# A change to a kernel

A Trainium2 kernel in raw Bass. Each change is traced through the code before it is run; then its result is given, and at the end why.

## The inputs

The reference program's inputs, by name, type and shape:

~~~text
x: float32 [64, 64, 128]
ctx_1024: float32 [64, 64, 128]
mask_Bx1x1xS2_bf1: bool [64, 1, 1, 64]
g_xattn: float32 [2]
g_ffn: float32 [2]
L0_xattn_Wq: float32 [128, 128]
L0_xattn_bq: float32 [128]
L0_xattn_Wqa: float32 [128, 16]
L0_xattn_bqa: float32 [16]
L0_xattn_Wk: float32 [128, 128]
L0_xattn_bk: float32 [128]
L0_xattn_Wka: float32 [128, 16]
L0_xattn_bka: float32 [16]
L0_xattn_Wv: float32 [128, 128]
L0_xattn_bv: float32 [128]
L0_xattn_Wt: float32 [128, 128]
L0_xattn_bt: float32 [128]
L0_xattn_Wp: float32 [128, 128]
L0_xattn_bp: float32 [128]
L0_ffn_W_router: float32 [128, 8]
L0_ffn_b_router: float32 [8]
L0_ffn_W1: float32 [8, 128, 512]
L0_ffn_b1: float32 [8, 512]
L0_ffn_W2: float32 [8, 512, 128]
L0_ffn_b2: float32 [8, 128]
L1_xattn_Wq: float32 [128, 128]
L1_xattn_Wk: float32 [128, 128]
L1_xattn_Wv: float32 [128, 128]
L1_xattn_Wo: float32 [128, 128]
L1_ffn_router_w: float32 [8, 128]
L1_ffn_w1: float32 [8, 128, 512]
L1_ffn_w2: float32 [8, 512, 128]
~~~

## The kernel

This version passes the check below. Parts that the changes do not touch are left out, as marked.

~~~python
from contextlib import ExitStack
import concourse.bass as bass
from concourse import mybir
ALU = mybir.AluOpType
ACT = mybir.ActivationFunctionType
F32 = mybir.dt.float32
F16 = mybir.dt.float16
U32 = mybir.dt.uint32
I32 = mybir.dt.int32
U8 = mybir.dt.uint8
AX = mybir.AxisListType.X
ds = bass.ds
P = 128
D = 128
SEQ = 64
NB = 64
NTOK = NB * SEQ
NT = NTOK // P
CT_TILES = 4
CHUNK = CT_TILES * P
NC = NTOK // CHUNK
NP = NC // 2
CB = CHUNK // SEQ
H, DH = 16, 8
HP = H // 2
HG = 4
E, FF, TOPK = 8, 512, 2
# ... lines 28 to 49 left out
def bc(ap, axis, n):
    shape = list(ap.shape)
    shape.insert(axis, n)
    return ap.unsqueeze(axis).broadcast_to(shape)
def build(nc, A, out):
    ctx = ExitStack()
    with ctx:
        def sb(name, shape, dt=F32):
            return ctx.enter_context(nc.sbuf_tensor(name, shape, dt))
        def sem(name):
            return ctx.enter_context(nc.semaphore(name))
# ... lines 61 to 66 left out
        XN = sb("XN", [P, NT, D])
        W = sb("W", [P, 11, D])
        wq, wqT, wk, wkT, wv, wtT, wp, wq1T, wk1T, wv1T, wo1T = (W[:, i, :] for i in range(11))
        wa = sb("wa", [P, 2, H])
# ... lines 71 to 80 left out
        ident = sb("ident", [P, P])
        ident16 = sb("ident16", [P, P], F16)
        tri16 = sb("tri16", [P, P], F16)
        ones16 = sb("ones16", [P, P], F16)
        hmask = sb("hmask", [P, H])
# ... lines 86 to 106 left out
        sel16 = sb("sel16", [P, NT, E], F16)
        cum16 = sb("cum16", [P, E], F16)
# ... lines 109 to 115 left out
        pack = sb("pack", [P, 2, CT_TILES, TOPK, ROW16], F16)
        turn = sb("turn", [1, XS_LEAD])
        zrow = sb("zrow", [P, ROW16], F16)
# ... lines 119 to 139 left out
        mask16 = sb("mask16", [NT, P], F16)
        mask_bias = sb("mask_bias", [P, NT])
        w1h = sb("w1h", [P, E * FF], F16)
        w1l = sb("w1l", [P, E * FF], F16)
# ... lines 144 to 146 left out
        def at(kb, shape, dt=F32):
            size = {F32: 4, U32: 4, F16: 2}[dt]
            n = 1
            for s in shape:
                n *= s
            a = int(kb * 256)
            assert a + n * size // 4 <= WORK // 4, (kb, shape)
            v = work[:, a:a + n * size // 4]
            if dt is not F32:
                v = v.bitcast(dt)
            names = "abcdef"[:len(shape)]
            if len(shape) > 1:
                v = v.rearrange(f"p ({' '.join(names)}) -> p {' '.join(names)}",
                                **{k: s for k, s in zip(names[1:], shape[1:])})
            return v
# ... lines 162 to 166 left out
        w2blk = at(24, [NT, 2, H])
# ... lines 168 to 170 left out
        gp = at(76, [NB, H])
# ... lines 172 to 181 left out
        kb16 = at(84, [H])
# ... lines 183 to 185 left out
        smx = at(84.75, [H])
# ... lines 187 to 190 left out
        padt = at(94, [E, 2, ROW16], F16)
        b2b = at(104, [E * D])
        xin = at(0, [XS_LEAD, 2, ROW16], F16)
        xgT = at(8.25, [2, 2, TILE], F16)
        hid = at(10.25, [2, FC, TILE])
        yrow = at(18.5, [XS_LEAD, 2, D])
        yc = at(44, [4, CT_TILES, TOPK, D])
# ... lines 198 to 215 stand in the diff
        k16 = at(28, [NC, 2, CHUNK], F16)
        pack_more = at(4, [2, CT_TILES, TOPK, ROW16], F16)
        w1raw1 = w2[:, 3 * HG * CHUNK // 2:3 * HG * CHUNK // 2 + 2 * FF].rearrange("p (u n) -> p u n", u=2)
        pexp = XN[:, NT // 2:NT, :].rearrange("p (u t) d -> p u (t d)", u=2)
        PS = ctx.enter_context(nc.psum_tensor("PS", [P, 8, 512], F32))
# ... lines 221 to 246 left out
        zero, filled = sem("zero"), sem("filled")
# ... lines 248 to 257 left out
        before = [0, rounds[0]]
# ... lines 259 to 265 left out
        ones_in = sem("ones_in")
        qk_in = [sem(f"qk_in{u}") for u in range(2)]
        qm_in = [sem(f"qm_in{u}") for u in range(2)]
# ... lines 269 to 279 stand in the diff
        y_spare = [w1h[:, u * 2 * YCOLS:(u + 1) * 2 * YCOLS].bitcast(F32) for u in range(2)]
        y_spare.append(w1l[:, 2 * YCOLS:4 * YCOLS].bitcast(F32))
        y_spare.append(XN[:, NT - YCOLS // D:NT, :].rearrange("p t d -> p (t d)"))
# ... lines 283 to 301 left out
        def tiles(c):
            return slice(c * CT_TILES, (c + 1) * CT_TILES)
        def cols(c):
            return slice(c * CHUNK, (c + 1) * CHUNK)
        def pair(p):
            return slice(2 * p * CT_TILES, (2 * p + 2) * CT_TILES)
        def group(l, p):
            return pair(p) if l == 0 or p < NP - 1 else tiles(p + NP - 1)
        def group_of(l, c):
            return c // 2 if l == 0 or c < NC - 2 else c - NP + 1
# ... lines 312 to 338 left out
        CT_BANK, CT_PREV = (2, 3, 2, 3, 3, 3, 3, 3), (None, None, 0, 1, 3, 4, 5, 6)
        V_BANK, V_PREV = (5, 4, 5, 4, 4, 5, 4, 5), (None, None, 0, 1, 3, None, 4, 5)
        DE, DEE = D + E, D + 2 * E
# ... lines 342 to 348 stand in the diff
        RANK0, TOTAL0 = 320, 384
        def attended_ps(c):
            return banks(2 * (c % 2), 1024).rearrange("p (b n) -> p b n", b=2)[:, :, 0:2 * DEE]\
# ... lines 352 to 354 left out
        def chunk_at(g, lead):
            k, rest = divmod(g - lead, CT_TILES)
            return k if rest == 0 and 0 <= k < NC else None
        GROUPS = (NP, NP + 1)
# ... lines 359 to 362 left out
        def route_at(step, g):
            return [k for k, at_ in enumerate(ROUTE[step]) if at_ == g]
        def max_stored(engine):
            for term in range(2):
                diag = nmax_dram[term].rearrange("j b n -> (j b) n")[0:HG * HG:HG + 1, :]
                engine.dma_start(diag, nmaxT[64 * term:64 * term + 64, :]).then_inc(n_out, 16)
# ... lines 369 to 376 stand in the diff
            def then(ins):
                n[0] += 1
                ins.then_inc(pool_step, 1)
                pool.wait_ge(pool_step, n[0])
            g = nc.gpsimd
            g.memset(ident[:], 0.0)
# ... lines 383 to 390 left out
            for t in (ident, ident16):
# ... lines 392 to 395 left out
            then(g.affine_select(out=hmask[:], in_=hmask[:], compare_op=ALU.is_ge, fill=0.0, base=0,
                                 pattern=[[-DH, H]], channel_multiplier=1))
            g.affine_select(out=hmask[:], in_=hmask[:], compare_op=ALU.is_ge, fill=0.0, base=DH - 1,
                            pattern=[[DH, H]], channel_multiplier=-1)
# ... lines 400 to 410 left out
            g.memset(zrow[:], 0.0).then_inc(zero, 1)
# ... lines 412 to 423 left out
            def scatter(l, c, parts=range(CT_TILES), terms=range(TOPK)):
                pool.wait_ge(pack_lo, l * NC + c + 1)
                if 1 in terms:
                    pool.wait_ge(rt[l]["packed"], c + 1)
                pool.wait_ge(rt[l]["ranked"], group_of(l, c) + 1)
                for s in parts:
                    for k in terms:
                        T = c * CT_TILES + s
                        g.indirect_dma_start(xs[l], bass.IndirectOffsetOnAxis(adr_i[:, k, T:T + 1], 0),
                                             pack_of(l, c)[:, s, k, :].bitcast(U32), None)\
                            .then_inc(scat[l][SCAT[l][c]], 16)
            def experts(l):
                def step(i, q):
                    pool.wait_ge(ff["yrow"][q % 2], (i + before[l]) * (XS_LEAD // 2) + q // 2 + 1)
                    g.tensor_tensor(turn[:, q:q + 1], lane[0:1, :], lane[0:1, :], ALU.mult).then_inc(ff["turn"][0], 1)
# ... lines 439 to 444 left out
            g.tensor_copy(X[:, :, D:DE], bc(crow_lg, 1, NT))
            for e in range(E):
                pool.wait_ge(xn_done, e + 1)
                g.tensor_tensor(X[:, tiles(e), 0:D], X[:, tiles(e), 0:D], bc(crow, 1, CT_TILES), ALU.add).then_inc(x_plus, 1)
# ... lines 449 to 452 left out
            for c in range(NC):
                for k in range(TOPK):
                    scatter(0, c, terms=(k,))
            experts(0)
            for c in range(NC):
# ... lines 458 to 476 stand in the diff
            def head_gathered(q):
                for u in range(2):
                    g.indirect_dma_start(xin[:, q, u, :].bitcast(U32), None, xs[1][0:FIX0, :],
# ... lines 480 to 499 left out
        def _(sp):
            def parts_store(which, c, parts16, s_):
                for third, part in enumerate(QK_PARTS[which]):
# ... lines 503 to 521 left out
            sp.wait_ge(zero, 1)
            sp.dma_start(nmax_dram.rearrange("t j b n -> (t j b n)").rearrange("(p m n) -> p m n", p=P, m=2),
                         bc(zrow[:, 0:D * 2], 1, 2)).then_inc(filled, 16)
# ... lines 525 to 562 left out
            sp.dma_start(q3[96:97, :, :, :].rearrange("p u r n -> p (u r n)").rearrange("p (m n) -> p m n", n=P),
                         bc(ones16[0:1, :], 1, 2 * HG * CHUNK // P)).then_inc(ones_in, 16)
            sp.dma_start(k3[96:104, :, :, :].rearrange("p u r n -> p (u r n)").rearrange("p (m n) -> p m n", n=P),
                         bc(ones16[0:8, :], 1, 3 * HG * CHUNK // P)).then_inc(ones_in, 16)
            sp.wait_ge(mask_rows, 1)
            sp.dma_start(mask_dram, mask16[:]).then_inc(mask_out, 16)
            def blocks(dst, which, c, s_):
                for j in range(HG):
                    sp.dma_start(dst[j:QK_ROWS:HG, c % 2, j, :, :], qk_dram[which][c, j:QK_ROWS:HG]).then_inc(s_, 16)
            def load(c):
# ... lines 573 to 576 left out
                if c >= 3:
                    sp.wait_ge(st_ps, CT_TILES * (c - 2))
# ... lines 579 to 582 left out
                sp.dma_start(kmask[96:97, u, :, :, :].rearrange("o j r n -> o (j r) n"),
                             row.broadcast_to([1, H, CHUNK])).then_inc(qk_in[u], 16)
            def load_blocks(c):
                sp.wait_ge(q_blank, c % 2 + 1)
                if c >= 2:
                    sp.wait_ge(st_ps, CT_TILES * (c - 1))
                blocks(qmask, 0, c, qm_in[c % 2])
            def load_max(c):
# ... lines 591 to 593 left out
                if c >= 2:
                    sp.wait_ge(st_ps, CT_TILES * (c - 1))
# ... lines 596 to 623 left out
            sp.wait_ge(st_ps, NT)
# ... lines 625 to 638 left out
        def _(pe):
            t = nc.tensor
            def mm(o, lhsT, rhs, start=True, stop=True):
                return t.matmul(o, lhsT, rhs, start=start, stop=stop, skip_group_check=True)
# ... lines 643 to 650 left out
            mm(PS[:, 5, D:D + 1], wa32[:, 0, :, :].rearrange("p j h -> p (j h)"), bcol[:, 0:1]).then_inc(fold_ps, 1)
            def q_logits(c):
# ... lines 653 to 655 left out
                mm(PS[j:j + 32, 6 + c // 4, :], wqqa, xnT[:, cols(c)]).then_inc(soft["logits"], 1)
# ... lines 657 to 689 left out
            def pool_(r, a):
# ... lines 691 to 701 left out
                mm(PS[:, 4 + a, :], w, xp[:, a * 512:(a + 1) * 512]).then_inc(soft["projected"], 1)
# ... lines 703 to 716 left out
            def values(c):
# ... lines 718 to 720 left out
                mm(PS[:, V_BANK[c], :], wv, ctT[:, cols(c)]).then_inc(v_ps, 1)
# ... lines 722 to 734 left out
            def route_rank(l, p):
# ... lines 736 to 744 left out
                mm(o, tri16[:], sel, start=False).then_inc(rt[l]["rank"], 1)
            def route_total(l):
                pe.wait_ge(rt[l]["count"], GROUPS[l])
                mm(PS[:, BANK_RANK[l], TOTAL0:TOTAL0 + E], ones16[:], cum16[:]).then_inc(rt[l]["rank"], 1)
            def key_parts(c):
# ... lines 750 to 752 left out
                mm(PS[:, BANK_K[c % 2], :], wk1T, ctT[:, cols(c)]).then_inc(qk_ps, 1)
            for step, m, n in ORDER:
# ... lines 755 to 761 left out
                elif step == "weights":
                    weights_transposed(m, n)
                elif step == "pool":
                    pool_(m, n)
                elif step == "keys":
                    keys(m)
                elif step == "key_logits":
                    key_logits(m)
                elif step == "fold":
                    (fold_transposed, fold_router)[m]()
                elif step == "choose":
                    route_rank(0, m)
                elif step == "values":
                    values(m)
                elif step == "attend":
                    attended(m)
            def experts(l):
# ... lines 779 to 783 left out
                def gather(i, q):
# ... lines 785 to 790 left out
                    o = PS[:, v, 0:TILE].bitcast(F16).rearrange("p (h u n) -> p h u n", h=2, u=2)
# ... lines 792 to 795 left out
                def up(i, q, e):
# ... lines 797 to 799 left out
                    for c in range(FC):
                        o = PF[:, (2 + 2 * v) * 512 + c * TILE:(2 + 2 * v) * 512 + (c + 1) * TILE]
                        for k, (w, h) in enumerate(((w1h, 0), (w1h, 1), (w1l, 0))):
                            ins = mm(o, w[:, ds(e * FF + c * P, P)], xgT[:, v, h, :], start=k == 0, stop=k == 2)
                    ins.then_inc(f["up"][v], 1)
                def down(i, q, e):
# ... lines 806 to 808 left out
                    for u in range(2):
                        for c in range(FC):
                            ins = mm(PS[:, 6 + v, u * D:(u + 1) * D], hid[:, v, c, u * P:(u + 1) * P],
# ... lines 812 to 815 left out
                def round_(i, first, last):
                    for q in range(XS_LEAD):
# ... lines 818 to 821 left out
                        elif not last:
# ... lines 823 to 826 left out
                        elif not first:
# ... lines 828 to 839 left out
            t.transpose(PS[:, 4, 0:NT], mask_f[:], ident[0:NT, 0:NT]).then_inc(mask_T, 1)
            def query_transposed(c):
# ... lines 842 to 844 left out
                for s in range(CT_TILES):
                    ins = t.transpose(PS[:, BANK_X3[c % 2], s * P:(s + 1) * P], XN[:, c * CT_TILES + s, :], ident[:])
                ins.then_inc(x3t_ps, 1)
            def query_projected(c):
# ... lines 849 to 851 left out
                mm(PS[:, BANK_Q[c % 2], :], wq1T, xnT1[:, c % 2, :]).then_inc(qk_ps, 1)
                for s in range(CT_TILES):
                    T = c * CT_TILES + s
                    ins = mm(PS[:, BANK_LG, T * E:(T + 1) * E], xnT1[:, c % 2, s * P:(s + 1) * P], wrc[:, 1, :])
# ... lines 856 to 862 left out
            for p in range(NP - 1):
                query(p)
            def scores(T):
# ... lines 866 to 870 left out
                for b in range(2):
                    q_ = slice(s * P + b * SEQ, s * P + (b + 1) * SEQ)
                    for r in range(HG):
                        ins = mm(PF[b * SEQ:(b + 1) * SEQ, r * 256:(r + 1) * 256], q3[0:97, c % 2, r, q_],
                                 kmask[0:97, c % 2, :, r, q_])
                ins.then_inc(s_ps, 1)
            def scores_by_key(T):
                c, s = T // CT_TILES, T % CT_TILES
                if s == 0:
                    pe.wait_ge(qm_in[c % 2], 16 * HG * (c // 2 + 1))
                    pe.wait_ge(n_in, 16 * (c + 1))
                if T >= 1:
                    pe.wait_ge(p_done, T)
                for b in range(2):
                    q_ = slice(s * P + b * SEQ, s * P + (b + 1) * SEQ)
                    for r in range(HG):
                        ins = mm(PF[b * SEQ:(b + 1) * SEQ, 1024 + r * 256:1024 + (r + 1) * 256],
                                 k3[0:104, c % 3, r, q_], qmask[0:104, c % 2, :, r, q_])
# ... lines 889 to 912 stand in the diff
                    pe.wait_ge(x3_done, T)
                mm(PS[:, 6, 0:DE], oT[:, T % 2, :], wox[:]).then_inc(o_ps, 1)
            for g in range(G0, G1):
# ... lines 916 to 928 stand in the diff
                    project_heads(g - 4)
                k = chunk_at(g, 3 - LEAD)
                if k is not None:
# ... lines 932 to 935 left out
                    t.transpose(PS[:, 7, 0:P // 2].bitcast(F16), nmax16.rearrange("p k n -> p (k n)"), ident16[:])\
                        .then_inc(nT_ps, 1)
                k = chunk_at(g, -2)
                if k is not None:
                    pe.wait_ge(nT_sb, k + 1)
                    for s in range(CT_TILES):
                        T = k * CT_TILES + s
# ... lines 943 to 949 stand in the diff
        @block.scalar
        def _(act):
            a = nc.scalar
            act.wait_ge(w_in, 16 * NW)
            a.activation(gt[:], g4[:], ACT.Tanh).then_inc(gates, 1)
            def load(c):
                act.wait_ge(xt_ps, c + 1)
                a.activation(xnT[:, cols(c)], PS[:, XT_BANK[c], :], ACT.Copy).then_inc(xt_done, 1)
                act.wait_ge(c_ps, c + 1)
                a.activation(ctT[:, cols(c)], PS[:, CT_BANK[c], :], ACT.Copy).then_inc(c_done, 1)
            def fold_copied():
                act.wait_ge(fold_ps, 2)
                a.activation(foldT.rearrange("p i d -> p (i d)"), PS[:, 4, :], ACT.Copy).then_inc(gates, 1)
            def route_high(l, c):
# ... lines 964 to 966 left out
                a.activation(pack_of(l, c)[:, :, 0, 0:D], XN[:, slots(l, c), :], ACT.Copy).then_inc(pack_hi, 1)
            def route_copy(l, c):
                act.wait_ge(pack_lo, l * NC + c + 1)
                a.activation(pack_of(l, c)[:, :, 1, 0:2 * D], pack_of(l, c)[:, :, 0, 0:2 * D], ACT.Copy).then_inc(rt[l]["packed"], 1)
            def route_exp(l, p):
                act.wait_ge(gap, l * NP + p + 1)
                a.activation(wexp[:, group(l, p)], wdif[:, group(l, p)], ACT.Exp).then_inc(gap_exp, 1)
            for step, m, n in ORDER:
                half = slice(n * 512, (n + 1) * 512)
                if step == "load":
                    load(m)
                elif step == "exp":
                    act.wait_ge(soft["shifted"], 2 * m + n + 1)
                    a.activation(se[:, half], sl[:, half], ACT.Exp, scale=float(DH) ** -0.5).then_inc(soft["exp"], 1)
                elif step == "pooled":
                    act.wait_ge(soft["pooled"], 2 * m + n + 1)
                    a.activation(xp[:, half], PS[:, 2 + n, :], ACT.Copy).then_inc(soft["pooled_sb"], 1)
                elif step == "keys":
                    act.wait_ge(gsem["ps"], m + 1)
                    act.wait_ge(consts, 2)
                    a.activation(g32[:, m * NB // 2:(m + 1) * NB // 2, 0:H], PS[:, 2 + m, :].rearrange("p (b h) -> p b h", h=H),
                                 ACT.Copy).then_inc(gsem["sb"], 1)
                elif step == "fold" and m == 0:
                    fold_copied()
                elif step == "keyparts":
                    for c in (2 * m, 2 * m + 1):
                        act.wait_ge(qk_ps, c + 1)
                        act.wait_ge(soft["head_prod"], 4)
                        a.activation(k16[:, c, 0, :], PS[:, BANK_K[c % 2], :], ACT.Copy).then_inc(qk_hi, 1)
                elif step == "choose":
# ... lines 997 to 999 left out
                elif step == "rows":
# ... lines 1001 to 1023 left out
            a.activation(mask_bias[:], PS[:, 4, 0:NT], ACT.Copy).then_inc(mask_sb, 1)
            act.wait_ge(ff["stored"][XS_LEAD - 1], STORED * rounds[0])
            def blanked(m, s_):
                a.activation(m.rearrange("p j r n -> p (j r n)").rearrange("p (m n) -> p m n", n=2 * D),
                             bc(zrow[:, 0:2 * D], 1, HG * HG * CHUNK // (2 * D)), ACT.Copy).then_inc(s_, 1)
# ... lines 1029 to 1032 left out
            for p in range(NP):
                for c in (2 * p, 2 * p + 1):
# ... lines 1035 to 1037 left out
                    a.activation(xnT1[:, c % 2, :], PS[:, BANK_X3[c % 2], :], ACT.Copy).then_inc(x3t_sb, 1)
                for c in (2 * p, 2 * p + 1):
                    act.wait_ge(qk_ps, NC + c + 1)
                    a.activation(q16[c][:, 0, :], PS[:, BANK_Q[c % 2], :], ACT.Copy, scale=QK_SCALE[0])\
                        .then_inc(qk_hi, 1)
            act.wait_ge(mask_sb, 1)
            for g in range(G0, G1):
                T = g
# ... lines 1046 to 1068 stand in the diff
                    if k >= 1:
                        act.wait_ge(n_out, 32 * k)
                    a.activation(nmaxT, PS[:, 7, 0:P // 2].bitcast(F16), ACT.Copy).then_inc(nT_sb, 1)
# ... lines 1072 to 1075 left out
                k = chunk_at(g, -2)
                if k is not None:
                    act.wait_ge(v9_ps, k + 1)
                    act.wait_ge(blank, 1)
                    if k >= 2:
# ... lines 1081 to 1087 stand in the diff
                        act.wait_ge(q_blank, 1)
                        act.wait_ge(n_out, 32)
                        max_loaded(act, 0)
# ... lines 1091 to 1101 left out
        def _(dve):
            n = [0]
            v_ = nc.vector
            def link(ins):
                n[0] += 1
                ins.then_inc(dve_step, 1)
                dve.wait_ge(dve_step, n[0])
            def tt(o, x, y, op):
                return v_.tensor_tensor(o, x, y, op)
            def norm_scale(t):
# ... lines 1112 to 1121 left out
                link(v_.tensor_scalar(y.bitcast(I32), z.bitcast(I32), -1.0, float(0x5F3759DF), ALU.mult, ALU.add))
                for _ in range(3):
                    link(v_.scalar_tensor_tensor(out=z, in0=y, scalar=-0.5, in1=y, op0=ALU.mult, op1=ALU.mult))
                    link(tt(z, z, x, ALU.mult))
                    link(v_.scalar_tensor_tensor(out=y, in0=z, scalar=1.5, in1=y, op0=ALU.add, op1=ALU.mult))
            def norm_rows(t, slot, done):
                for s in range(t.stop - t.start):
                    T = t.start + s
                    ins = v_.tensor_scalar(XN[:, slot + s, :], X[:, T, 0:D], mv[:, T, 0:1], rstd[:, T:T + 1],
                                           ALU.subtract, ALU.mult)
                    if s % CT_TILES == CT_TILES - 1:
                        ins.then_inc(done, 1)
            def norm(t, slot, done):
                norm_scale(t)
                tt(std[:, t], nwt[:, 0, 0:t.stop - t.start], rstd[:, t], ALU.mult)
                norm_rows(t, slot, done)
            def split_w1(l, raw, e):
                dve.wait_ge(w1_in[l][e % 2], 16 * (e // 2 + 1))
                o = slice(e * FF, (e + 1) * FF)
                link(v_.tensor_scalar(w1h[:, o], raw[:, e % 2, :], WSCALE, None, ALU.mult))
                v_.scalar_tensor_tensor(out=w1l[:, o], in0=raw[:, e % 2, :], scalar=WSCALE, in1=w1h[:, o],
                                        op0=ALU.mult, op1=ALU.subtract).then_inc(w1_lo[l], 1)
            def load(c):
# ... lines 1145 to 1149 left out
                if c == 0:
                    dve.wait_ge(w_in, 16 * NW)
                    dve.wait_ge(consts, 1)
                    v_.tensor_copy(wa32[:, :, :, 0:H], bc(wa[:], 2, 4)).then_inc(fold_in, 1)
                    v_.tensor_scalar(centre, ident[:], 1 / D, None, ALU.subtract)
# ... lines 1155 to 1157 left out
                    v_.tensor_copy(wqqa[:, 0:H], PS[:, 4, 0:H])
                    v_.tensor_scalar(wtp[:, 0:D], PS[:, 4, D:2 * D], gt[:, 0:1], None, ALU.mult)
                    v_.tensor_scalar(wqp[:, 0:D], PS[:, 4, 2 * D:3 * D], gt[:, 0:1], None, ALU.mult)
                    v_.tensor_copy(wrc[:].rearrange("p l e -> p (l e)"), PS[:, 5, 2 * D:2 * D + 2 * E])
                    v_.tensor_scalar(wka_bk, wa32[:, 1, 0, :], bcol[:, 1:2], None, ALU.mult)
                    link(tt(crow, PS[:, 5, 0:D], bpb[:], ALU.add))
                    v_.tensor_scalar(crow, crow, gt[:, 0:1], None, ALU.mult)
# ... lines 1165 to 1174 left out
            def shift(r, a):
                half = slice(a * 512, (a + 1) * 512)
                g3 = sl[:, half].rearrange("p (g l) -> p g l", l=SEQ)
# ... lines 1178 to 1182 left out
                else:
                    dve.wait_ge(soft["logits"], NC + a + 1)
                    link(tt(g3, PS[:, 6 + a, :].rearrange("p (g l) -> p g l", l=SEQ),
                            bc(kb16[:, a * CB:(a + 1) * CB], 2, SEQ), ALU.add))
                link(v_.tensor_reduce(mx, g3, AX, ALU.max))
                tt(g3, g3, bc(mx, 2, SEQ), ALU.subtract).then_inc(soft["shifted"], 1)
            def weights(r, a):
                e3 = se[:, a * 512:(a + 1) * 512].rearrange("p (g l) -> p g l", l=SEQ)
                g_ = slice(a * CB, (a + 1) * CB)
                dve.wait_ge(soft["exp"], 2 * r + a + 1)
                link(v_.tensor_reduce(ssum[:, g_], e3, AX, ALU.add))
                link(v_.reciprocal(srec[:, g_], ssum[:, g_]))
                tt(e3, e3, bc(srec[:, g_], 2, SEQ), ALU.mult).then_inc(soft["weights"], 1)
            def weight_blocks(r, a):
                dve.wait_ge(soft["wT"], 2 * r + a + 1)
                dve.wait_ge(consts, 2)
                for hb in range(2):
                    ph = slice(hb * 64, hb * 64 + 64)
                    o = w2blk.rearrange("p (a j s) b h -> p a s j b h", a=2, j=4)[ph, a, :, :, hb, :]
                    i_ = PS[ph, a, :].rearrange("p (s j h) -> p s j h", s=4, j=4)[:, :, :, 0:H]
                    ins = v_.tensor_copy(o, i_)
                ins.then_inc(soft["blocks"], 1)
            def heads(r, a):
                dst, bias = ((pq, bcol[:, 0:1]), (pkv, bcol[:, 1:2]))[r]
                b_ = slice(a * NB // 2, (a + 1) * NB // 2)
                dve.wait_ge(soft["projected"], 2 * r + a + 1)
                p3 = prod.rearrange("p (b h) -> p b h", h=H)[:, b_, :]
                link(tt(p3, PS[:, 4 + a, :].rearrange("p (b h) -> p b h", h=H), bc(hmask[:], 1, NB // 2), ALU.mult))
# ... lines 1211 to 1213 left out
                if r == 0:
                    tt(gp[:, b_, :], bc(wa[:, 1, :], 1, NB // 2), bc(pq[:, b_], 2, H), ALU.mult).then_inc(gsem["moving"], 1)
# ... lines 1216 to 1218 left out
            def scaled_values(c):
# ... lines 1220 to 1222 left out
                v_.scalar_tensor_tensor(out=uT[:, c % 2, :].rearrange("p (b l) -> p b l", l=SEQ),
                                        in0=PS[:, V_BANK[c], :].rearrange("p (b l) -> p b l", l=SEQ),
                                        scalar=bcol[:, 2:3], in1=bc(pkv[:, c * CB:(c + 1) * CB], 2, SEQ),
                                        op0=ALU.add, op1=ALU.mult).then_inc(u_done, 1)
# ... lines 1227 to 1244 left out
            def route_choose(l, p):
# ... lines 1246 to 1256 left out
                tt(wdif[:, t], rmax[:, 2, t], rmax[:, 0, t], ALU.subtract).then_inc(gap, 1)
# ... lines 1258 to 1262 left out
            def route_rows(l, p):
# ... lines 1264 to 1266 left out
                tt(a_, PS[:, BANK_RANK[l], RANK0:RANK0 + width(t) * E].rearrange("p (s e) -> p s e", e=E),
                   bc(expert_row[:], 1, width(t)), ALU.add).then_inc(rt[l]["rank_read"], 1)
# ... lines 1269 to 1281 left out
            def route_weights(l, p):
                t = group(l, p)
                dve.wait_ge(gap_exp, l * NP + p + 1)
# ... lines 1285 to 1289 left out
            def route_table(l):
# ... lines 1291 to 1305 left out
                def count(B, at_, o_er, o_row, m):
# ... lines 1307 to 1309 left out
                    if o_row is not None:
                        link(tt(B, B, bc(jump[:], 1, m), ALU.mult))
# ... lines 1312 to 1317 left out
                else:
# ... lines 1319 to 1322 left out
                    link(v_.tensor_scalar(alt, er, float(P), float(FIX0), ALU.mult, ALU.add))
                    link(tt(alt, alt, row, ALU.subtract))
                    link(tt(alt, alt, er2, ALU.mult))
# ... lines 1326 to 1336 left out
            for step, m, a in ORDER:
                if step == "load":
                    load(m)
                elif step == "logits":
                    shift(m, a)
                elif step == "weights":
                    weights(m, a)
                elif step == "pool":
                    weight_blocks(m, a)
                elif step == "heads":
                    heads(m, a)
                elif step == "keys":
                    key_bias(m)
                elif step == "split":
                    split_w1(0, w1raw, m)
                elif step == "fold" and m == 1:
                    fold_logits()
                elif step == "table":
                    route_table(0)
                elif step == "route":
                    norm_scale(pair(m))
                elif step == "keyparts":
                    for c in (2 * m, 2 * m + 1):
                        dve.wait_ge(qk_hi, c + 1)
                        tt(k16[:, c, 1, :], PS[:, BANK_K[c % 2], :], k16[:, c, 0, :], ALU.subtract)\
                            .then_inc(qk_lo, 1)
                elif step == "choose":
# ... lines 1364 to 1366 left out
                elif step == "rows":
# ... lines 1368 to 1371 left out
                elif step == "scale":
                    scaled_values(m)
                elif step == "add":
                    residual(m)
            def parts_of_projection(c):
                dve.wait_ge(qk_hi, NC + c + 1)
                v_.scalar_tensor_tensor(out=q16[c][:, 1, :], in0=PS[:, BANK_Q[c % 2], :],
                                        scalar=QK_SCALE[0], in1=q16[c][:, 0, :],
                                        op0=ALU.mult, op1=ALU.subtract).then_inc(qk_lo, 1)
            def experts(l):
                f, i0 = ff, before[l]
                def parts(i, q):
# ... lines 1384 to 1386 left out
                    v_.tensor_copy(xgT[:, v, :, :].rearrange("p h n -> p (h n)"), PS[:, v, 0:TILE].bitcast(F16))\
                        .then_inc(f["xT_sb"][v], 1)
                def result(i, q):
# ... lines 1390 to 1395 left out
                    if l == 0:
                        e = dve.value_load(eidx_i[0:1, l, ds(i * XS_LEAD + q, 1)], min_val=0, max_val=E - 1)
                        tt(yrow[:, q, :, :], y, bc(b2b[:, ds(e * D, D)], 1, 2), ALU.add).then_inc(f["biased"][0], 1)
                        dve.wait_ge(f["biased"][0], i * XS_LEAD + q + 1)
                        y = yrow[:, q, :, :]
                    for u in range(2):
                        w = xin[:, q, u, :].bitcast(F32)[:, D + 1:D + 2]
                        ins = v_.tensor_scalar(yrow[:, q, u, :], y[:, u, :], w, None, ALU.mult)
                    ins.then_inc(f["yrow"][v], 1)
                def round_(i, first, last):
                    for q in range(XS_LEAD):
                        if q < XS_LEAD - 1:
                            parts(i, q + 1)
                        elif not last:
# ... lines 1410 to 1412 left out
                        elif not first:
# ... lines 1414 to 1436 left out
            link(v_.tensor_copy(mask_f[:], mask_u8[:]))
            v_.tensor_scalar(mask16[:], mask_f[:], -1.0, -MASKED, ALU.add, ALU.mult)
            link(v_.tensor_scalar(mask_f[:], mask_f[:], -1.0, None, ALU.add))
# ... lines 1440 to 1449 stand in the diff
                    combine(0, c)
                dve.wait_ge(x_ff[0], 2 * p + 2)
                norm(pair(p), pair(p).start, xn3)
# ... lines 1453 to 1455 left out
            for g in range(G0, G1):
                k = g + LEAD - 1
                if k in (0, 1):
                    parts_of_projection(NC - 2 + k)
# ... lines 1460 to 1493 stand in the diff
                    dve.wait_ge(s_ps, T + 1)
                    v_.tensor_reduce(rmaxq[:, c % 2, s, :], banks(0, 1024).rearrange("p (h k) -> p h k", h=H),
                                     AX, ALU.max).then_inc(s_max, 1)
                    if s == CT_TILES - 1:
# ... lines 1498 to 1500 left out
                        link(v_.tensor_scalar(nmax.rearrange("p (j r s) -> p s r j", j=HG, r=HG),
                                              rmaxq[:, c % 2, :, :].rearrange("p s (r j) -> p s r j", r=HG),
                                              -1.0, None, ALU.mult))
                        link(v_.tensor_copy(nmax16[:, 0, :], nmax))
                        tt(nmax16[:, 1, :], nmax, nmax16[:, 0, :], ALU.subtract).then_inc(n_ready, 1)
# ... lines 1506 to 1518 left out
                k = chunk_at(g, 3)
# ... lines 1520 to 1522 left out
                if k is not None:
# ... lines 1524 to 1528 left out
_OUT = ((NB, SEQ, D), "float32")
def kernel(**inputs):
# ... lines 1531 to 1534 left out
    col = lambda a: a.reshape(D, 1)
    def by_group(a):
        z = np.zeros((4, 32), a.dtype)
        z[:, :H] = a
# ... lines 1539 to 1545 stand in the diff
        "g": np.concatenate([v["g_xattn"], v["g_ffn"]]).reshape(1, 4),
        "W": np.stack([v["L0_xattn_Wq"], v["L0_xattn_Wq"].T, v["L0_xattn_Wk"], v["L0_xattn_Wk"].T, v["L0_xattn_Wv"],
                       v["L0_xattn_Wt"].T, v["L0_xattn_Wp"], by_lane(v["L1_xattn_Wq"].T), by_lane(v["L1_xattn_Wk"].T),
                       v["L1_xattn_Wv"].T, wo]),
# ... lines 1550 to 1553 left out
        "bp": v["L0_xattn_bp"].reshape(1, D), "br": v["L0_ffn_b_router"].reshape(1, E),
        "b1": v["L0_ffn_b1"].reshape(E, FC, P).transpose(2, 0, 1).reshape(P, E * FC),
        "b2": v["L0_ffn_b2"].reshape(1, E * D),
# ... lines 1557 to 1567 left out
    return r.results[0]["out"].reshape(_OUT[0])
~~~

## The check

Each version is built for the chip and then run in the instruction-level simulator with its race detector on. The run must end, and the outputs must be finite and agree with the reference within bounds. A version can fail by a data race, a semaphore race, a deadlock, NaN or inf, wrong values, a read of memory that it has not written, or a refusal by the build. The simulator fills memory that was never written with NaN and refuses most reads of bytes that still belong to an earlier tile. The race detector takes semaphore waits and drains, with what follows from them, as order. Queue order serves between TensorE's matmuls and transposes, except in the row-tile case below; on another engine it does not order a compute instruction's write after an earlier compute instruction's read, whatever the distance. It also counts as data races, when nothing orders them, two engines on one PSUM bank and 32-partition quadrant, reads included; two matmuls from different row tiles of one tiling mode into one bank and quadrant; and two Pool instructions in which different Q7 cores both read or both write the same 16 partitions, the cores being counted from each operand's start partition. A wait on an engine's compute instruction covers its earlier compute instructions. Most reads of SBUF or PSUM bytes last written under another tensor's name are refused, padding included.

## Change 1, to the kernel above

~~~diff
--- before.py
+++ after.py
@@ -198,18 +198,17 @@
         fixs = at(104, [7, ROW16], F16)
         qmask = at(0, [2, HG, HG, CHUNK], F16)
         kmask = at(77.5, [2, HG, HG, CHUNK], F16)
-        p16 = at(40, [2, 2, 1024], F16)
+        oTs = at(44, [2, 4 * SEQ])
         q3 = at(32, [2, HG, CHUNK], F16)
         k3 = w2[:, 0:3 * HG * CHUNK // 2].bitcast(F16).rearrange("p (u r n) -> p u r n", u=3, r=HG)
         rmaxq = at(48, [2, CT_TILES, H])
         nmax = at(48.5, [CT_TILES * H])
         nmax16 = at(48.75, [2, CT_TILES * H], F16)
         nmaxT = at(49, [P], F16)
-        orec = at(49.25, [32])
-        onorm = at(49.5, [2, HP * 2 * DH])
+        orec = at(49.25, [H])
+        onorm = at(49.5, [H * DH])
         oT = at(50.5, [2, P])
-        v9h = at(68, [2, CT_TILES, H, 2, DH + 1], F16)
-        v9l = at(72.5, [2, CT_TILES, H, 2, DH + 1], F16)
+        v9 = at(68, [2, CT_TILES, H, 2, DH + 1])
         xnT1 = at(40, [2, CHUNK])
         q16 = [w[:, 2 * s * CHUNK:2 * (s + 1) * CHUNK].rearrange("p (h n) -> p h n", h=2)
                for w, s in ((w1l, 0), (w1l, 1), (w1h, 0), (w1h, 1), (w1h, 2), (w1h, 3), (w1l, 2), (w1l, 3))]
@@ -269,11 +268,11 @@
         q_blank, k_blank = sem("q_blank"), sem("k_blank")
         n_out = sem("n_out")
         n_in = sem("n_in")
-        v9_ps, v9_sb, v9_lo = sem("v9_ps"), sem("v9_sb"), sem("v9_lo")
+        v9_ps, v9_sb = sem("v9_ps"), sem("v9_sb")
         s_ps, s_max = sem("s_ps"), sem("s_max")
         n_ready, nT_ps, nT_sb = sem("n_ready"), sem("nT_ps"), sem("nT_sb")
-        st_ps, p_done, p_hi, p_lo, p_lo_last = (sem(k) for k in ("st_ps", "p_done", "p_hi", "p_lo", "p_lo_last"))
-        av_ps, o_norm = sem("av_ps"), sem("o_norm")
+        st_ps, p_done = sem("st_ps"), sem("p_done")
+        av_ps, av_sb, head_ps, o_norm = (sem(k) for k in ("av_ps", "av_sb", "head_ps", "o_norm"))
         oT_ps, oT_sb, o_ps, x3_done = sem("oT_ps"), sem("oT_sb"), sem("o_ps"), sem("x3_done")
         stored = sem("stored")
         YC = (6, 4)
@@ -342,7 +341,6 @@
         PART_STORES = 3 * 16
         QK_LOADS = 3 + HG
         LEAD = 6
-        LAST_LO = 5
         G0, G1 = -LEAD - 2, NT + 10
         BANK_RANK = (6, 7)
         BANK_Q, BANK_K, BANK_X3, BANK_LG = (2, 5), (4, 5), (3, 4), 6
@@ -369,8 +367,10 @@
         def max_loaded(engine, c):
             engine.dma_start(qmask[96:104, c % 2, :, :, :].rearrange("p j r n -> p j (r n)"),
                              nmax_dram.rearrange("t j b n -> (t j) b n")).then_inc(n_in, 16)
-        def low_part(T):
-            return (p_lo, T + 1) if T < NT - LAST_LO else (p_lo_last, T + 1 - NT + LAST_LO)
+        VB = 2 * (DH + 1)
+        def weighted(T):
+            return PS[:, 4, (T % 2) * HG * SEQ:(T % 2 + 1) * HG * SEQ]
+        HEADS_PS, TURNED_PS = PS[:, 5, 0:H * (DH + 1)], PS[:, 5, 2 * P:3 * P]
         @block.gpsimd
         def _(pool):
             n = [0]
@@ -458,19 +458,13 @@
                 rows, s_, value = y_slot(0, c)
                 pool.wait_ge(s_, value)
                 g.tensor_tensor(rows[:, :, 0, :], rows[:, :, 0, :], rows[:, :, 1, :], ALU.add).then_inc(y_sum, 1)
-            for step in range(NT + 16):
-                if step < NT - LAST_LO:
-                    pool.wait_ge(p_hi, step + 1)
-                    if step >= 2:
-                        pool.wait_ge(av_ps, step - 1)
-                    g.tensor_tensor(p16[:, step % 2, 1, :], pexp[:, step % 2, :], p16[:, step % 2, 0, :],
-                                    ALU.subtract).then_inc(p_lo, 1)
-                p_, rest = divmod(step - 16, 2 * CT_TILES)
-                if 0 <= p_ < NP - 2:
-                    scatter(1, 2 * p_ + rest // CT_TILES, (rest % CT_TILES,))
-                elif NP - 2 <= p_ < NP and rest % CT_TILES == 0:
+            for c in range(NC):
+                if c < NC // 2:
+                    for s in range(CT_TILES):
+                        scatter(1, c, (s,))
+                else:
                     for k in range(TOPK):
-                        scatter(1, 2 * p_ + rest // CT_TILES, terms=(k,))
+                        scatter(1, c, terms=(k,))
             pool.wait_ge(table, 2)
             for u in range(2):
                 pool.wait_ge(*scattered(1, u))
@@ -889,24 +883,33 @@
                 ins.then_inc(st_ps, 1)
             def weigh(T):
                 c, s = T // CT_TILES, T % CT_TILES
-                pe.wait_ge(*low_part(T))
+                pe.wait_ge(p_done, T + 1)
                 if s == 0:
-                    pe.wait_ge(v9_lo, c + 1)
+                    pe.wait_ge(v9_sb, c + 1)
+                if T >= 2:
+                    pe.wait_ge(av_sb, T - 1)
+                for r in range(HG):
+                    for j in range(HG):
+                        h = r * HG + j
+                        ins = mm(weighted(T)[32 * j:32 * j + VB, r * SEQ:(r + 1) * SEQ],
+                                 v9[:, c % 2, s, h, :, :].rearrange("p b n -> p (b n)"),
+                                 pexp[:, T % 2, h * SEQ:(h + 1) * SEQ])
+                ins.then_inc(av_ps, 1)
+            def heads_by_query(T):
+                pe.wait_ge(av_sb, T + 1)
                 if T >= 1:
                     pe.wait_ge(o_norm, T)
-                for hp in range(HP):
-                    for k, (h, v) in enumerate(((0, v9h), (0, v9l), (1, v9h))):
-                        ins = mm(PS[:, 4, hp * 36:(hp + 1) * 36], p16[:, T % 2, h, hp * P:(hp + 1) * P],
-                                 v[:, c % 2, s, 2 * hp:2 * hp + 2, :, :].rearrange("p h b n -> p (h b n)"),
-                                 start=k == 0, stop=k == 2)
-                ins.then_inc(av_ps, 1)
+                for r in range(HG):
+                    for b in range(2):
+                        o = HEADS_PS[b * SEQ:(b + 1) * SEQ, r * HG * (DH + 1):(r + 1) * HG * (DH + 1)]
+                        ins = mm(o.rearrange("p (j n) -> p j n", j=HG), oTs[:, T % 2, r * SEQ:(r + 1) * SEQ],
+                                 ident[:].rearrange("p (j n) -> p j n", j=HG)[:, :, b * (DH + 1):(b + 1) * (DH + 1)])
+                ins.then_inc(head_ps, 1)
             def heads_transposed(T):
                 pe.wait_ge(o_norm, T + 1)
                 if T >= 1:
                     pe.wait_ge(oT_sb, T)
-                for b in range(2):
-                    ins = t.transpose(PS[:, 5, b * P:(b + 1) * P], onorm[:, b, :], ident[:])
-                ins.then_inc(oT_ps, 1)
+                t.transpose(TURNED_PS, onorm, ident[:]).then_inc(oT_ps, 1)
             def project_heads(T):
                 pe.wait_ge(oT_sb, T + 1)
                 if T >= 1:
@@ -916,13 +919,18 @@
                 if 0 <= g < NT:
                     if g == 0:
                         pe.wait_ge(qk_lo, 2 * NC)
+                        pe.wait_ge(zero, 1)
+                        for u in range(2):
+                            mm(weighted(u), zrow[:, 0:P], zrow[:, 0:HG * SEQ])
                     scores_by_key(g)
                 if 0 <= g + LEAD < NT:
                     scores(g + LEAD)
                 if g == -LEAD:
                     query(NP - 1)
+                if 0 <= g - 1 < NT:
+                    weigh(g - 1)
                 if 0 <= g - 2 < NT:
-                    weigh(g - 2)
+                    heads_by_query(g - 2)
                 if 0 <= g - 3 < NT:
                     heads_transposed(g - 3)
                 if 0 <= g - 4 < NT:
@@ -943,7 +951,7 @@
                         ins = mm(PS[:, 7, s * D:(s + 1) * D], ctT[:, T * P:(T + 1) * P], wv1T)
                     ins.then_inc(v9_ps, 1)
                 for k in route_at("rank", g):
-                    pe.wait_ge(v9_lo, min(2 * k + 5, NC))
+                    pe.wait_ge(v9_sb, min(2 * k + 5, NC))
                     route_rank(1, k)
             route_total(1)
             experts(1)
@@ -1046,23 +1054,20 @@
                 if 0 <= T < NT:
                     act.wait_ge(st_ps, T + 1)
                     if T >= 2:
-                        act.wait_ge(*low_part(T - 2))
+                        act.wait_ge(av_ps, T - 1)
                     a.activation(pexp[:, T % 2, :], banks(2, 1024), ACT.Exp, bias=mask_bias[:, T:T + 1]).then_inc(p_done, 1)
-                    act.wait_ge(p_done, T + 1)
+                T = g - 1
+                if 0 <= T < NT:
+                    act.wait_ge(av_ps, T + 1)
                     if T >= 2:
-                        act.wait_ge(av_ps, T - 1)
-                    a.activation(p16[:, T % 2, 0, :], pexp[:, T % 2, :], ACT.Copy).then_inc(p_hi, 1)
+                        act.wait_ge(head_ps, T - 1)
+                    a.activation(oTs[:, T % 2, :], weighted(T), ACT.Copy).then_inc(av_sb, 1)
                 T = g - 3
                 if 0 <= T < NT:
                     act.wait_ge(oT_ps, T + 1)
                     if T >= 2:
                         act.wait_ge(o_ps, T - 1)
-                    for h2 in range(2):
-                        ph = slice(h2 * 64, h2 * 64 + 64)
-                        ins = a.activation(oT[ph, T % 2, :].rearrange("p (b q) -> p b q", b=2),
-                                           PS[ph, 5, 0:2 * P].rearrange("p (b h q) -> p b h q", b=2, h=2)[:, :, h2, :],
-                                           ACT.Copy)
-                    ins.then_inc(oT_sb, 1)
+                    a.activation(oT[:, T % 2, :], TURNED_PS, ACT.Copy).then_inc(oT_sb, 1)
                 k = chunk_at(g, 3 - LEAD)
                 if k is not None:
                     act.wait_ge(nT_ps, k + 1)
@@ -1081,7 +1086,7 @@
                         act.wait_ge(av_ps, CT_TILES * (k - 1))
                     for hb in range(2):
                         ph = slice(hb * 64, hb * 64 + 64)
-                        ins = a.activation(v9h[ph, k % 2, :, :, hb, 0:DH].rearrange("p s h d -> p (s h) d"),
+                        ins = a.activation(v9[ph, k % 2, :, :, hb, 0:DH].rearrange("p s h d -> p (s h) d"),
                                            PS[ph, 7, :].rearrange("p (n d) -> p n d", d=DH), ACT.Copy)
                     ins.then_inc(v9_sb, 1)
                     if k == 0:
@@ -1440,10 +1445,9 @@
             v_.tensor_scalar(mask_f[:], mask_f[:], BIG, None, ALU.mult).then_inc(mask_rows, 1)
             v_.tensor_scalar(wox[:], wox[:], gt[:, 1:2], None, ALU.mult)
             link(v_.memset(cum16[:], 0.0))
-            v_.memset(v9l, 0.0)
-            link(v_.memset(v9h, 0.0))
+            link(v_.memset(v9, 0.0))
             for hb in range(2):
-                ins = v_.memset(v9h[hb * 64:hb * 64 + 64, :, :, :, hb, DH:DH + 1].rearrange("p u s h n -> p (u s h) n"), 1.0)
+                ins = v_.memset(v9[hb * 64:hb * 64 + 64, :, :, :, hb, DH:DH + 1].rearrange("p u s h n -> p (u s h) n"), 1.0)
             ins.then_inc(blank, 1)
             for p in range(NP):
                 for c in (2 * p, 2 * p + 1):
@@ -1460,34 +1464,18 @@
                 if k == 2:
                     dve.wait_ge(xnT1_read, NC)
                     tt(X[:, :, D:DE], PS[:, BANK_LG, 0:NT * E].rearrange("p (t e) -> p t e", e=E), bc(std[:], 2, E), ALU.mult)
-                k = chunk_at(g, -1)
-                if k is not None:
-                    dve.wait_ge(v9_sb, k + 1)
-                    for hb in range(2):
-                        ph = slice(hb * 64, hb * 64 + 64)
-                        v9 = [v[ph, k % 2, :, :, hb, 0:DH].rearrange("p s h d -> p (s h) d") for v in (v9h, v9l)]
-                        ins = tt(v9[1], PS[ph, 7, :].rearrange("p (n d) -> p n d", d=DH), v9[0], ALU.subtract)
-                    ins.then_inc(v9_lo, 1)
                 T = g - 5
                 if 0 <= T < NT:
                     dve.wait_ge(o_ps, T + 1)
                     tt(X[:, T, :], X[:, T, :], PS[:, 6, 0:DE], ALU.add).then_inc(x3_done, 1)
                 T = g - 3
                 if 0 <= T < NT:
-                    o = PS[:, 4, 0:HP * 36].rearrange("p (m h b n) -> p m h b n", m=HP, h=2, b=2)
-                    rec = orec.rearrange("p (m h b) -> p b m h", b=2, m=HP)
-                    dve.wait_ge(av_ps, T + 1)
-                    link(v_.reciprocal(orec, PS[:, 4, 0:HP * 36].rearrange("p (k n) -> p k n", n=DH + 1)[:, :, DH]))
+                    o = HEADS_PS.rearrange("p (h n) -> p h n", n=DH + 1)
+                    dve.wait_ge(head_ps, T + 1)
+                    link(v_.reciprocal(orec, o[:, :, DH]))
                     if T >= 1:
                         dve.wait_ge(oT_ps, T)
-                    for b in range(2):
-                        ins = tt(onorm[:, b, :].rearrange("p (h m d) -> p m h d", h=2, m=HP), o[:, :, :, b, 0:DH],
-                                 bc(rec[:, b, :, :], 3, DH), ALU.mult)
-                    ins.then_inc(o_norm, 1)
-                T = g - 1
-                if NT - LAST_LO <= T < NT:
-                    dve.wait_ge(p_hi, T + 1)
-                    tt(p16[:, T % 2, 1, :], pexp[:, T % 2, :], p16[:, T % 2, 0, :], ALU.subtract).then_inc(p_lo_last, 1)
+                    tt(onorm.rearrange("p (h d) -> p h d", d=DH), o[:, :, 0:DH], bc(orec, 2, DH), ALU.mult).then_inc(o_norm, 1)
                 T = g + LEAD
                 if 0 <= T < NT:
                     c, s = T // CT_TILES, T % CT_TILES
@@ -1539,7 +1527,7 @@
         return z.reshape(P, 1)
     def by_lane(w):
         return w.reshape(D, HG, HG, DH).transpose(0, 1, 3, 2).reshape(D, D)
-    wo = v["L1_xattn_Wo"].T.reshape(HP, 2, DH, D).transpose(1, 0, 2, 3).reshape(D, D)
+    wo = v["L1_xattn_Wo"].T
     arrays = {
         "x": v["x"].reshape(NTOK, D), "ctx": v["ctx_1024"].reshape(NTOK, D),
         "mask": v["mask_Bx1x1xS2_bf1"].reshape(NT, P).view(np.uint8),
~~~

### Trace

1. Hunks in order.
- Buffers: `p16` out; `oTs` fp32 [2,256] at 44 KiB; `orec` [16], `onorm` [128]; `v9h`/`v9l` become fp32 `v9` at 68 KiB.
- Semaphores: `v9_lo`, `p_hi`, `p_lo`, `p_lo_last` out; `av_sb`, `head_ps` in.
- `LAST_LO` out.
- `low_part` out; `VB` = 18; `weighted(T)` = bank 4, columns 0:256 or 256:512; `HEADS_PS` = bank 5, 0:144; `TURNED_PS` = bank 5, 256:384.
- Pool: low-part subtraction out, layer-1 scatters in a plain loop.
- PE: new `weigh` (fp32, 16 matmuls), new `heads_by_query`, one transpose.
- PE loop: two zeroing matmuls at g = 0; `weigh(g - 1)`, `heads_by_query(g - 2)`.
- `route_rank(1, k)` waits on `v9_sb`.
- ScalarE: exp waits on `av_ps`; new copy `weighted(T)` to `oTs`; one copy of `TURNED_PS`.
- ScalarE writes `v9`.
- VectorE memsets `v9`.
- VectorE: `v9l` block and last low parts out; normalisation reads `HEADS_PS`.
- Host: `wo` unpermuted.

2. Space. `v9` is 2·4·16·2·9·4 = 9216 bytes, so 68 to 77 KiB, below `kmask` at 77.5. `oTs` is 2048 bytes, 44 to 46 KiB, above `xnT1` (40 to 44) and below `rmaxq` (48). `onorm` is 512 bytes, 49.5 to 50. All are views of `work` and none collides with a neighbour of this phase.

3. Operands. In `weigh`, lhsT is [128, 18] fp32, rhs [128, 64] fp32, and the output starts at partition 32·j = 0, 32, 64, 96. The Trainium skill, page "TensorE: Matmul & The Clock Gate", states that a column tile is set by the output's start partition at those four values. All the new matmuls contract over 128 partitions, so no second row tile appears. In `heads_by_query`, lhsT is [128, 64], rhs [128, 4, 9], output [64, 4, 9] from partition 0 or 64. The zeroing matmul takes fp16 `zrow[:, 0:P]` and `zrow[:, 0:256]`; `blanked` already reads `zrow[:, 0:2 * D]`, so the width exists. No printed operand breaks a stated rule.

4. First writers. `weigh` writes only partitions 32j to 32j+17, while the ScalarE copy reads all 128. Are partitions 18 to 31 of each quadrant unwritten or stale? `mm(weighted(u), zrow[:, 0:P], zrow[:, 0:HG * SEQ])` writes zeros over both halves, after `pe.wait_ge(zero, 1)`. Later `start=True` matmuls clear written-bits and leave data, so the gaps stay 0. The earlier ScalarE readers of bank 4 (the `mask_bias` and `xnT1` copies among them) precede the last `qk_hi` increment, which `pe.wait_ge(qk_lo, 2 * NC)` covers through `parts_of_projection`. `v9` is memset whole before `blank`.

5. Values. `weighted` holds partition 32j + 9b + n, column 64r + q, for head h = 4r + j. The identity slice `[:, :, b*9:(b+1)*9]` selects rows 32j + 9b + n, so `HEADS_PS[64b + q, 36r + 9j + n]` is column 9h + n. VectorE reads it as `p (h n)`, with the sum at n = 8. `onorm` is (h d), and the transpose puts 8h + d on partitions, which matches the plain `L1_xattn_Wo.T`. The arithmetic is consistent.

6. SBUF reuse. `pexp[:, T % 2]`: exp(T) waits `av_ps >= T - 1`, the end of `weigh(T - 2)`, its last reader; T = 2 needs 1, T = 31 needs 30. `oTs[:, T % 2]`: the copy waits `head_ps >= T - 1`, and the reader waits `av_sb >= T + 1`. `v9`: the write for chunk k waits `av_ps >= 4(k - 1)`, and the reader waits `v9_sb >= c + 1`. `onorm`: `dve.wait_ge(oT_ps, T)` precedes the write. These four are closed by the quoted waits.

7. Bank 4. Both halves of `weighted` share one bank and all four quadrants. The Trainium skill, page "PSUM — Partial Sum Buffer", states that two engines on one bank and quadrant collide even at disjoint columns, and the check counts that as a data race. Run the loops:
- ScalarE step 0: exp(0), `p_done` = 1.
- PE step 1: `weigh(0)`, `av_ps` = 1.
- ScalarE step 1: exp(1), `p_done` = 2; then the copy of `weighted(0)` (columns 0:256), which waits `av_ps >= 1` and gives `av_sb` = 1.
- PE step 2: `scores_by_key(2)` waits `p_done >= 2`; `weigh(1)` waits `p_done >= 2`, and `if T >= 2` skips the `av_sb` wait. It writes columns 256:512.

Is the copy of `weighted(0)` ordered before `weigh(1)`? `p_done` = 2 comes from the instruction before that copy, so it does not cover it. The first PE wait that covers it is `pe.wait_ge(av_sb, T + 1)` in `heads_by_query(0)`, which stands after `weigh(1)` in step 2. Is the copy ordered after `weigh(1)`? It waits only for `av_ps >= 1`, not 2. The waits of `scores(8)` are left out; its printed partner, the `s_max` reduce of tile 7 in VectorE step 1, waits on `s_ps` and not on `av_sb`. Both accesses are released by the end of exp(1), and nothing printed orders one after the other.

8. The same pair later. `weigh(16)` waits `av_sb >= 15`, the copy of tile 14, while the copy of tile 15 follows exp(16) on ScalarE. `weigh(31)` waits `av_sb >= 30` beside the copy of tile 30. The wait guards the same columns and never the other half, so the TensorE write and ScalarE read of bank 4 are unordered on every tile from 1 to 31.

9. Bank 5. In PE step 3, `heads_transposed(0)` waits `o_norm >= 1` and writes `TURNED_PS` right after `heads_by_query(1)` has raised `head_ps` to 2. That value releases `reciprocal(orec, o[:, :, DH])` for tile 1, and `dve.wait_ge(oT_ps, T)` comes only after it. A VectorE read meets a TensorE write in bank 5. The ScalarE copy of `TURNED_PS` for tile 0 waits only `oT_ps >= 1` and is likewise unordered with VectorE's reads for tile 1. These conflicts come one step after that of step 7.

10. Progress. `weigh(4k)` in PE step 4k+1 needs `v9_sb` from ScalarE step 4k−2. `heads_by_query(T)` in step T+2 needs the copy in ScalarE step T+1, and `o_norm >= T` from VectorE step T+2, whose waits `head_ps >= T` and `oT_ps >= T - 1` are met in PE step T+1. Every printed wait points to an earlier PE step, so no cycle forms. Each new semaphore has one incrementing engine, counting 1 to 32.

11. Removed waits. The Pool waits on `p_hi` and `av_ps` guarded the removed subtraction, which read `pexp` and `p16` and wrote `p16`; `scatter` keeps its waits on `pack_lo`, `packed` and `ranked`. With the VectorE reader of bank 7 gone, `v9_sb` marks the last read before `route_rank(1, k)`. `ROUTE` and the waits before the `nmax16` transpose are left out.

12. Weighing. Space, operands, first writes, values and progress hold on the printed lines. The bank 4 pair of step 7, `weigh(1)` against the ScalarE copy of `weighted(0)`, lacks an ordering on every schedule and is met first; the bank 5 pairs follow. The forecast is a data race by PSUM bank conflict.

Verdict before the run: it fails with a data race (chance of passing: 3 in 100).

### Result

The version failed with a data race.

~~~text
PsumBankConflict: PSUM bank conflict (core 0): PE WRITE(PS) and the earlier Activation READ(PS) both use PSUM bank 4, partitions 0-31, and nothing orders them: the earlier instruction is Activation instruction #244 and engine PE is only synchronized with Activation instructions through #243.
Prior Instruction I-10903 : ACT Activation wait:S[av_ps]>=1 out=[dt.float32@work_set+11264:[[28032, 128], [1, 256]]] in=[dt.float32@PS_set+2048:[[4096, 128], [1, 256]], 0, 1, 0] func=ActivationFunctionType.Copy  update:S[av_sb]++1
Current Instruction I-5764 :  PE Matmult wait:S[p_done]>=2 out=[dt.float32@PS_set+2304:[[4096, 18], [1, 64]]] in=[dt.float32@XN_set+3072:[[4096, 128], [1, 64]], dt.float32@work_set+17696:[[28032, 128], [1, 18]]] start_tensor_calc=True stop_tensor_calc=True tile_size=(128, 32) tile_position=(0, 0) 
~~~

## Trying a fix

Step 7 found it: Activation #244 is the `weighted(0)` copy (`av_ps` 1), I-5764 `weigh(1)` (`p_done` 2, bank 4, offset 2304); PE knows #243, exp(1). `weigh(T)` needs `av_sb` T. For step 9, heads join bank 6, whose reader is VectorE too.

~~~diff
--- before.py
+++ after.py
@@ -371,5 +371,5 @@
         def weighted(T):
             return PS[:, 4, (T % 2) * HG * SEQ:(T % 2 + 1) * HG * SEQ]
-        HEADS_PS, TURNED_PS = PS[:, 5, 0:H * (DH + 1)], PS[:, 5, 2 * P:3 * P]
+        HEADS_PS, TURNED_PS = PS[:, 6, 2 * P:2 * P + H * (DH + 1)], PS[:, 5, 2 * P:3 * P]
         @block.gpsimd
         def _(pool):
@@ -887,6 +887,6 @@
                 if s == 0:
                     pe.wait_ge(v9_sb, c + 1)
-                if T >= 2:
-                    pe.wait_ge(av_sb, T - 1)
+                if T >= 1:
+                    pe.wait_ge(av_sb, T)
                 for r in range(HG):
                     for j in range(HG):
~~~

`weigh(T)` now follows the copy of tile T-1, made in ScalarE step T from PE work up to step T: no cycle. Bank 5 keeps ScalarE as its only reader. In bank 6, columns 256:400 miss 0:136; VectorE's `o_ps` wait puts its reads after PE's writes, and `o_norm` holds the next `heads_by_query` until those reads end. The risk is a bank 6 or 7 order resting on left-out waits; a pass is likely. Chance of passing: 86 in 100.

The patched version passed the check.

The run confirms that both edits together satisfy the check; neither was tested alone, so no run shows that the move of `HEADS_PS` to bank 6 is needed, though the printed lines of step 9 call for it or for more waits, and the patched version was not run on a chip. ScalarE is the only reader of bank 5 within the tile steps alone: before them `parts_of_projection` reads it on VectorE through `BANK_Q`, and `pe.wait_ge(qk_lo, 2 * NC)` puts that read before the tile writes. The patch cures the fault: `weigh(T)` now really follows the copy of tile T − 1. It gives up overlapping that copy with `weigh(T)`, which the alternating halves of bank 4 had left open and the bank rule forbids.

## Why change 1 failed

The deciding rule, from the Trainium skill, page "PSUM — Partial Sum Buffer", goes by bank and quadrant, so two halves of a bank are no double buffer. By that page a chip raises `PSUM_COLLISION` and the reader mostly gets wrong data when the two overlap (not run on a chip). Before the change, `pe.wait_ge(o_norm, T)` stood in `weigh` and held each write behind VectorE's read of bank 4.

The trace in hindsight. Step 7 decided it and named the reported pair. It rested partly on the left-out waits of `scores(8)`; the message settles that they did not order the copy. Step 8's "every tile from 1 to 31" rests on the left-out `ROUTE`, since the `v9_sb` wait before `route_rank(1, k)` could cover single tiles; the failing run stopped at tile 1. Step 9's conflicts were not reached by a run; the patched version puts `HEADS_PS` and `TURNED_PS` in different banks. Step 2 did not weigh `yc`, which also starts at 44; the patched version keeps that layout. Step 11 rested on left-out waits, which the patched version leaves unchanged. Its "the VectorE reader of bank 7 gone" holds only for the `v9l` block: `route_rows` reads `BANK_RANK[l]` on VectorE, which is bank 7 for layer 1.

To carry over. When a raw Bass change places two PSUM regions in one bank, as alternating halves or as neighbouring stages, check that waits order every two accesses to that bank and quadrant by different engines, reads included, one way or the other, and not only those to the same columns. Run the first trips by hand, where a guard such as `if T >= 2` skips the wait.
